# A change to a kernel

A Trainium2 kernel in raw Bass. Each change is traced through the code before it is run; then its result is given, and at the end why.

## The inputs

The reference program's inputs, by name, type and shape:

~~~text
x: float32 [8, 512, 256]
ctx_1024: float32 [8, 512, 256]
L0_xattn_Wq: float32 [256, 256]
L0_xattn_bq: float32 [256]
L0_xattn_Wk: float32 [256, 256]
L0_xattn_bk: float32 [256]
L0_xattn_Wv: float32 [256, 256]
L0_xattn_bv: float32 [256]
L0_xattn_Wo: float32 [256, 256]
L0_xattn_bo: float32 [256]
L0_ffn_W1: float32 [8, 1024, 256]
L0_ffn_b1: float32 [8, 1024]
L0_ffn_W2: float32 [8, 256, 1024]
L0_ffn_b2: float32 [8, 256]
~~~

## The kernel

This version passes the check below. Parts that the changes do not touch are left out, as marked.

~~~python
from contextlib import ExitStack
import concourse.bass as bass
from concourse import mybir
F32 = mybir.dt.float32
F32R = mybir.dt.float32r
ALU = mybir.AluOpType
ACT = mybir.ActivationFunctionType
AX = mybir.AxisListType
P = 128
B = 8
S = 512
D = 256
H = 16
HD = D // H
INTER = 1024
C = S // P
F = D // P
OC = INTER // P
QUADS = H // 4
UNITS = QUADS * 16
# ... lines 21 to 23 left out
SCALE = float(HD) ** -0.5
SLOTS = ((0, 0), (1, 0), (0, 1), (1, 1))
ZROW, MROW = 64, 96
# ... lines 27 to 32 stand in the diff
FIRST_ORDER = ((1, 0), (0, 0), (1, 1), (0, 1))
FIRST_BANKS = (0, 4, 1, 5)
# ... lines 35 to 37 left out
LAST_WO_UNITS, LAST_WO_BANKS = (59, 60, 61, 63), (4, 5, 6, 1)
LAST_SUMS_BANK, LAST_INV_BANK = 2, 3
LAST_YT_BANKS = (4, 5)
LAST_Z_BANKS = (0, 3, 7, 2)
def xattn_ffn(nc, x, ctxT, wqT, bq, wkT, bk, wvT, bv, woT, bo, w1, b1, w2T, b2, out):
    with ExitStack() as stack:
        def sb(name, shape, dt=F32):
            return stack.enter_context(nc.sbuf_tensor(name, shape, dt))
        def pb(name):
            return stack.enter_context(nc.psum_tensor(name, [P, S], F32))
        def sem(name):
            return stack.enter_context(nc.semaphore(name))
        ident = sb("ident", [P, P])
        ones = sb("ones", [P, P])
        pick = sb("pick", [P, 4, 2])
# ... lines 53 to 73 stand in the diff
        rstd = [sb(f"rstd{i}", [P, C]) for i in range(2)]
        shift = [sb(f"shift{i}", [P, C]) for i in range(2)]
        hi = sb("hi", [P, 2, 2, S], F32R)
        lo = sb("lo", [P, 2, 2, S], F32R)
        qs = sb("qs", [P, H, S], F32R)
        ks = sb("ks", [P, H, S], F32R)
        v_nat = sb("v_nat", [P, C, D])
# ... lines 81 to 84 left out
        probs = [sb(f"probs{i}", [P, 4, S]) for i in range(2)]
        even_ctx = sb("even_ctx", [P, S])
        even_sum = sb("even_sum", [P, S])
        pair_ctx = sb("pair_ctx", [P, S])
        odd_sum = sb("odd_sum", [P, S])
# ... lines 90 to 108 stand in the diff
        misc = [pb("misc0"), pb("misc1")]
        misc += st_bank + nat_bank + [pv_bank]
        const_qk = sem("const_qk")
        const_in = sem("const_in")
        x_loaded = sem("x_loaded")
        ctx_loaded = sem("ctx_loaded")
        ffn_loaded = sem("ffn_loaded")
        stacked = [sem(f"stacked{g}") for g in range(QUADS)]
# ... lines 117 to 120 left out
        stored = sem("stored")
# ... lines 122 to 124 left out
        act_set = sem("act_set")
# ... lines 126 to 130 left out
        qk_done = sem("qk_done")
        v_done = sem("v_done")
        wo_done = sem("wo_done")
        b2_done = sem("b2_done")
        yT_done = sem("yT_done")
        z_done = sem("z_done")
        w21_done = sem("w21_done")
        exp_done = sem("exp_done")
# ... lines 139 to 144 stand in the diff
        b2_ready = sem("b2_ready")
        w21_first = sem("w21_first")
        w21_ready = sem("w21_ready")
# ... lines 148 to 154 left out
        y_ready = sem("y_ready")
        out_ready = sem("out_ready")
        stat_done = [sem("xstat_done"), sem("ystat_done")]
        aggr_done = [sem("xaggr_done"), sem("yaggr_done")]
        root_step = [sem("xroot_step"), sem("yroot_step")]
        rstd_ready = [sem("xrstd_ready"), sem("yrstd_ready")]
# ... lines 161 to 167 stand in the diff
        b2_part_ready = sem("b2_part_ready")
# ... lines 169 to 173 left out
        last_attn = sem("last_attn")
# ... lines 175 to 181 stand in the diff
        def nat_of(n):
            return nat_bank[n % NATS if n < UNITS - 1 else 1]
        def nats_of(b, u, post, prep):
            if not post and FIRST_LEAD + 2 * u < u + LEAD:
                return [(b, FIRST_LEAD + 2 * u + i) for i in range(2)]
            n = u + LEAD
            if n < UNITS:
# ... lines 189 to 195 stand in the diff
        def wait_apart(eng, s, value):
            wait(eng, s, value)
            if not isinstance(value, int):
                eng.sem_inc(passed[eng.engine], 1)
        def turns(eng, turn):
# ... lines 201 to 204 left out
            turn(B - 2, True, True, False)
            turn(B - 1, True, False, False)
        block = stack.enter_context(nc.Block())
        @block.sync
        def _(sp):
            def load_x(b):
# ... lines 211 to 216 stand in the diff
                sp.dma_start(b1_in[:, :], b1[b].rearrange("(p o) -> p o", o=OC)).then_inc(ffn_loaded, 16)
                sp.dma_start(b2_in[:, :], b2[b].rearrange("(a d) -> a d", a=1)).then_inc(ffn_loaded, 16)
            def stack_quad(b, g, blocks_done=(3, 4)):
                wait_apart(sp, lo_ready, 4 * b + blocks_done[g // 2])
                wait_apart(sp, st_done, UNITS * (b - 1) + 16 * g + 16)
                rows = slice(64 * (g % 2), 64 * (g % 2) + 64)
                for s, halves in enumerate(SLOTS):
                    for which, dst in ((0, qs), (1, ks)):
                        src = (hi, lo)[halves[which]]
                        sp.dma_start(dst[16 * s:16 * s + 16, 4 * g:4 * g + 4, :].bitcast(F32),
                                     src[rows, which, g // 2, :].bitcast(F32)).then_inc(stacked[g], 16)
            def store_max(b, g):
                wait_apart(sp, max_ready, 4 * b + g + 1)
                wait_apart(sp, st_done, UNITS * (b - 1) + 16 * g + 16)
                for r, src in enumerate((max_hi, max_lo)):
                    dst = qs[MROW + r:MROW + r + 1, 4 * g:4 * g + 4, :].bitcast(F32)
                    sp.dma_start(dst.rearrange("a h (c t) -> a (h c) t", c=C),
                                 src[:, :].bitcast(F32)).then_inc(max_rows, 16)
# ... lines 235 to 241 stand in the diff
                wait_apart(sp, odd_copied, n + 1)
# ... lines 243 to 245 left out
            def save_inverse(b, pair):
                n = 2 * b + pair
# ... lines 248 to 259 left out
            def turn(b, post, prep, load):
# ... lines 261 to 263 left out
                store_max(b, 1)
                if post:
# ... lines 266 to 269 left out
                    load_ffn(b)
# ... lines 271 to 276 stand in the diff
                store_max(b, 3)
                if post:
# ... lines 279 to 318 stand in the diff
            sp.wait_ge(stored, 32 * B)
        @block.tensor
        def _(pe):
            mm = nc.tensor.matmul
# ... lines 323 to 338 left out
            def pv(b, n):
                g, kc = n // 4, n % 4
                if kc == 0:
                    wait(pe, v_stacked, 4 * b + g + 1)
                    pair = 2 * b + g // 2
                    if g % 2:
                        wait(pe, even_out, pair + 1)
                    else:
                        wait(pe, odd_out, pair)
                wait(pe, exp_done, UNITS * b + 4 * n + 4)
                for j in range(4):
                    last = mm(pv_bank[32 * j:32 * j + 32, :], vs[:, kc, 4 * g + j, :],
# ... lines 351 to 356 stand in the diff
                                               normed[:, c, f * P:(f + 1) * P], ident[:, :])
                last.then_inc(done, 1)
            def xT(b, f, bank):
                wait(pe, norm_ready[0], 4 * b + 4)
                transposeT(bank, f, xT_done)
            def yT(b, f, bank):
                wait(pe, norm_ready[1], 4 * b + 4)
                transposeT(bank, f, yT_done)
            def maxT(b, g, bank):
                wait(pe, max_done, UNITS * b + 16 * g + 16)
                nc.tensor.transpose(misc[bank][0:16, 0:P], neg_max[:, g % 2, :],
# ... lines 368 to 404 stand in the diff
                f, o = n // OC, n % OC
                if n == 0:
                    wait(pe, ffn_loaded, 64 * (b + 1))
                last = mm(misc[bank][:, 0:D], w1_in[:, o, f * P:(f + 1) * P], w2_in[:, o, :],
                          start=(o == 0), stop=(o == OC - 1))
                if o == OC - 1:
                    last.then_inc(w21_done, 1)
            def jobs(b, u, post, prep):
# ... lines 413 to 480 left out
                if u in W21_UNITS[1]:
                    n = W21_UNITS[1].index(u)
                    if n == 0:
                        wait(pe, out_ready, 2 * b - 1 if post else 0)
                        wait(pe, max_ready, 4 * b + 4)
                    w21_part(b, OC + n, 0)
                if not prep and u in LAST_WO_UNITS:
                    c = LAST_WO_UNITS.index(u)
                    if c == 0:
# ... lines 490 to 497 stand in the diff
                    maxT(b + 1, 0, 1)
            def turn(b, post, prep, load):
                for u in range(UNITS):
                    st(b, u)
                    for row, n in nats_of(b, u, post, prep):
                        nat(row, n)
                    if u % 4 == 2:
                        if u > 4:
                            pv(b, u // 4 - 1)
# ... lines 507 to 514 stand in the diff
            pe.wait_ge(pool_set, 3)
# ... lines 516 to 526 stand in the diff
            for n in range(OC):
# ... lines 528 to 539 left out
            pe.wait_ge(exp_done, UNITS * B)
            for c in range(C):
                last = mm(misc[LAST_SUMS_BANK][:, 8 * c:8 * c + 8], odd_sum[:, c * P:(c + 1) * P],
                          pick[:, :, :].rearrange("p j t -> p (j t)"), start=True, stop=True)
            last.then_inc(last_sums, 1)
            pe.wait_ge(last_recip, 1)
            for c in range(C):
                last = mm(misc[LAST_INV_BANK][:, c * P:(c + 1) * P],
                          even_sum[:, c * P:(c + 1) * P], ident[:, :], start=True, stop=True)
# ... lines 549 to 556 stand in the diff
            for c in range(C):
                mm(misc[LAST_Z_BANKS[c]][:, 0:D], ones[:, :], b2_part[:, 0, :], start=True, stop=False)
            pe.wait_ge(norm_ready[1], 4 * LAST + 2)
            pe.wait_ge(last_norm, 2)
            for f in range(F):
                transposeT(LAST_YT_BANKS[f], f, yT_done)
# ... lines 563 to 571 stand in the diff
            def exp(b, u):
# ... lines 573 to 576 left out
                act.activation(probs[kc % 2][:, j, :], st_bank[u % 2][:, :], ACT.Exp).then_inc(exp_done, 1)
            def xT_copy(b, f, bank):
# ... lines 579 to 590 stand in the diff
                for g in (2 * m, 2 * m + 1):
                    wait(act, stacked[g], 128 * b)
                act.activation(hi[:, which, m, :], misc[bank][:, :], ACT.Identity,
                               bias=bqk[:, which, m:m + 1]).then_inc(hi_ready, 1)
            def even_quad(b, pair):
                n = 2 * b + pair
                wait(act, pv_done, 16 * b + 8 * pair + 4)
                wait(act, odd_out, n)
                wait(act, sums_in, 32 * n)
                act.activation(even_sum[:, :], pv_bank[:, :], ACT.Copy).then_inc(even_out, 1)
            def mask_even(b, pair):
                n = 2 * b + pair
                wait(act, even_out, n + 1)
                act.activation(even_ctx[:, :], even_sum[:, :], ACT.Copy,
                               scale=half_lo[:, 0:1]).then_inc(even_masked, 1)
# ... lines 606 to 610 left out
            def normalise(which, b, src, c0, c1):
                wait(act, rstd_ready[which], b + 1)
                for c in range(c0, c1):
                    act.activation(normed[:, c, :], src[:, c, :], ACT.Identity, bias=shift[which][:, c:c + 1],
                                   scale=rstd[which][:, c:c + 1]).then_inc(norm_ready[which], 1)
            def b2_copy(b):
                wait(act, b2_done, b + 1)
                wait(act, yb_ready, b)
                act.activation(b2_all[:, :], misc[0][:, 0:D], ACT.Copy).then_inc(b2_ready, 1)
            def w21_copy_first(b):
                wait(act, w21_done, 2 * b + 1)
                wait(act, w21_ready, b)
                act.activation(w21_half[:, :], misc[1][:, 0:D], ACT.Copy).then_inc(w21_first, 1)
# ... lines 624 to 632 stand in the diff
                    if post:
# ... lines 634 to 637 left out
                    if prep:
                        if u == 6:
                            wait(act, xT_done, 2 * (b + 1))
                            wait(act, yT_done, 2 * (b - 1) if post else 0)
# ... lines 642 to 653 left out
                    if not prep and u == 57:
                        wait(act, sums_in, 32 * (2 * b + 1))
                        act.activation(odd_sum[:, :], even_sum[:, :], ACT.Copy,
                                       scale=half_hi[:, 0:1]).then_inc(last_even, 1)
                    if post:
                        if u == 32:
                            b2_copy(b - 1)
                        if u == 33:
                            wait(act, xT_done, 2 * (b + 2) if prep else 0)
                            wait(act, yT_done, 2 * (b - 1))
                        if u in (33, 34):
                            normalise(1, b - 1, y, 2 * (u - 33), 2 * (u - 33) + 2)
                        if u == 37:
                            yT_copy(b - 1, 0, 0, prep)
                    if u == 35:
                        odd_quad(b, 0)
                    if post and u == 38:
# ... lines 671 to 694 stand in the diff
                g = n // 16
# ... lines 696 to 700 left out
            def max_halves(b, g, bank):
                wait(dve, maxT_done, 4 * b + g + 1)
                wait(dve, max_rows, 32 * (4 * b + g))
                dve.tensor_copy(max_hi[:, :], misc[bank][0:16, 0:P]).then_inc(maxhi_ready, 1)
# ... lines 705 to 707 left out
            def statistics(which, b, src, c0, c1):
                wait(dve, aggr_done[which], 4 * b)
                for c in range(c0, c1):
                    dve.bn_stats(stats[which][:, c, :], src[:, c, :]).then_inc(stat_done[which], 1)
            def aggregate(which, b):
                wait(dve, stat_done[which], 4 * b + 4)
                wait_apart(dve, norm_ready[which], 4 * b)
                for c in range(C):
                    dve.bn_aggr(mean_var[which][:, c, :], stats[which][:, c, :]).then_inc(aggr_done[which], 1)
            def lo_half(b, i, bank, order=QK_ORDER):
                which, m = order[i]
                wait(dve, hi_ready, 4 * b + i + 1)
# ... lines 720 to 730 stand in the diff
                wait(dve, odd_copied, n + 1)
                wait(dve, even_masked, n + 1)
                wait(dve, attn_ready, n)
                dve.scalar_tensor_tensor(pair_ctx[:, :], pv_bank[:, :], half_hi[:, 0:1], even_ctx[:, :],
                                         ALU.mult, ALU.add).then_inc(odd_out, 1)
            def invert(b, pair):
                n = 2 * b + pair
                wait_apart(dve, sums_in, 32 * n + 32)
                wait_apart(dve, inv_saved, 32 * n)
                dve.reciprocal(inv_small[:, :], sums[:, :]).then_inc(recip_ready, 1)
# ... lines 741 to 760 stand in the diff
                        row_max(row, n)
                    u0, row = (0, b + 1) if not post else (None, None)
                    if u >= 56 and load:
                        u0, row = 56, b + 2
                    if u0 is not None:
                        if u == u0:
                            wait(dve, x_loaded, 16 * (row + 1))
                        if u in (u0, u0 + 1):
                            c = 2 * (u - u0)
                            statistics(0, row, x_in, c, c + 2)
                        if u == u0 + 2:
                            aggregate(0, row)
                    if post:
                        if u == 3:
                            odd_quad(b - 1, 1)
                        if u == 11:
# ... lines 777 to 784 stand in the diff
                    if u == 24:
                        max_halves(b, 2, 0)
                    if post:
                        if u in (26, 29):
                            half = (u - 26) // 3
                            y_half(b - 1, half, 1 - half)
# ... lines 791 to 796 left out
                    if post and u in (46, 50):
                        half = (u - 46) // 4
# ... lines 799 to 806 left out
            halves = ident[:, :].rearrange("p (j h d) -> p h j d", j=4, h=2)
            dve.tensor_reduce(half_lo[:, :], halves[:, 0], AX.XY, ALU.add).then_inc(dve_set, 1)
            dve.tensor_reduce(half_hi[:, :], halves[:, 1], AX.XY, ALU.add).then_inc(dve_set, 1)
            dve.wait_ge(x_loaded, 16)
            statistics(0, 0, x_in, 0, 4)
            aggregate(0, 0)
# ... lines 813 to 823 stand in the diff
                row_max(0, n)
# ... lines 825 to 827 left out
            dve.wait_ge(pv_done, 16 * B)
            dve.wait_ge(last_even, 1)
            dve.scalar_tensor_tensor(odd_sum[:, :], pv_bank[:, :], half_lo[:, 0:1], odd_sum[:, :],
                                     ALU.mult, ALU.add).then_inc(last_comb, 1)
            dve.wait_ge(even_masked, 2 * B)
# ... lines 833 to 838 stand in the diff
            dve.wait_ge(recip_ready, 2 * B)
            dve.tensor_copy(even_sum[:, :].rearrange("p (k i) -> p k i", i=HD),
                            inv_small[:, :].unsqueeze(2).to_broadcast([P, 32, HD])).then_inc(last_recip, 1)
# ... lines 842 to 856 stand in the diff
            aggregate(1, LAST)
            dve.wait_ge(rstd_ready[1], B)
            dve.wait_ge(yT_done, 2 * LAST)
# ... lines 860 to 872 stand in the diff
        def _(pool):
            def inverse_root(which, b):
                wait(pool, aggr_done[which], 4 * b + 4)
                wait_apart(pool, norm_ready[which], 4 * b)
                pool.tensor_scalar(var_eps[which][:, :], mean_var[which][:, :, 1], EPS, None,
                                   ALU.add).then_inc(root_step[which], 1)
                wait(pool, root_step[which], 3 * b + 1)
                pool.tensor_tensor(rstd[which][:, :], var_eps[which][:, :], neg_half[:, :],
                                   ALU.pow).then_inc(root_step[which], 1)
# ... lines 882 to 885 left out
                pool.tensor_scalar(shift[which][:, :], shift[which][:, :], -1.0, None,
                                   ALU.mult).then_inc(rstd_ready[which], 1)
# ... lines 888 to 894 left out
            def divide(b, pair):
# ... lines 896 to 931 stand in the diff
                if prep:
                    inverse_root(0, b + 1)
                if post:
                    v_stack(b, 3)
                    divide(b - 1, 1)
# ... lines 937 to 952 stand in the diff
            pool.affine_select(out=ident[:, :], in_=ident[:, :], compare_op=ALU.not_equal, fill=1.0, base=0,
# ... lines 954 to 962 left out
            pool.wait_ge(rows_set, 3)
# ... lines 964 to 972 stand in the diff
    import numpy as np
# ... lines 974 to 1003 left out
~~~

## The check

Each version is built for the chip and then run in the instruction-level simulator with its race detector on. The run must end, and the outputs must be finite and agree with the reference within bounds. A version can fail by a data race, a semaphore race, a deadlock, NaN or inf, wrong values, a read of memory that it has not written, or a refusal by the build. The simulator fills memory that was never written with NaN and refuses most reads of bytes that still belong to an earlier tile.

## Change 1, to the kernel above

~~~diff
--- before.py
+++ after.py
@@ -27,6 +27,9 @@
 KN, KS = MROW, MROW + 2
 NATS = 3
 LAST = B - 1
+B2_STEPS = 11
+WQ, WK, WV, WO = range(4)
+ATTN_SPLIT = 56
 QK_ORDER = ((1, 0), (1, 1), (0, 0), (0, 1))
 QK_UNITS = (8, 9, 15, 16, 17, 19, 20, 21)
 QK_BANKS = (0, 1, 0, 1)
@@ -53,21 +56,19 @@
         half_lo = sb("half_lo", [P, 1])
         half_hi = sb("half_hi", [P, 1])
         neg_half = sb("neg_half", [P, C])
-        wq_in = sb("wq_in", [P, F, D])
-        wq = sb("wq", [P, F, D])
-        wk = sb("wk", [P, F, D])
-        wv = sb("wv", [P, F, D])
-        wo = sb("wo", [P, F, D])
+        w_hi = sb("w_hi", [P, 4, F, D], F32R)
+        w_lo = sb("w_lo", [P, 4, F, D], F32R)
         bq_in = sb("bq_in", [P, 2])
         bqk = sb("bqk", [P, 2, 2])
-        bv_all = sb("bv_all", [P, 2, D])
+        bv_all = sb("bv_all", [P, 1, D])
         bo_all = sb("bo_all", [P, D])
         x_in = sb("x_in", [P, C, D])
-        x_bo_next = sb("x_bo_next", [P, C, D])
-        x_bo = sb("x_bo", [P, C, D])
+        ctx_hi = sb("ctx_hi", [P, F, S], F32R)
+        ctx_lo = sb("ctx_lo", [P, F, S], F32R)
         ctx_in = sb("ctx_in", [P, F, S])
         normed = sb("normed", [P, C, D])
-        normedT = sb("normedT", [P, F, S])
+        normedT_hi = sb("normedT_hi", [P, F, S], F32R)
+        normedT_lo = sb("normedT_lo", [P, F, S], F32R)
         stats = [sb(f"stats{i}", [P, C, 6]) for i in range(2)]
         mean_var = [sb(f"mean_var{i}", [P, C, 2]) for i in range(2)]
         var_eps = [sb(f"var_eps{i}", [P, C]) for i in range(2)]
@@ -90,19 +91,20 @@
         sums = sb("sums", [P, 32])
         inv_small = sb("inv_small", [P, 32])
         inv_sum = sb("inv_sum", [P, S])
-        attnT = sb("attnT", [P, 2, S])
+        attnT_hi = sb("attnT_hi", [P, 2, S], F32R)
+        attnT_lo = sb("attnT_lo", [P, 2, S], F32R)
         y = sb("y", [P, C, D])
-        y_b = sb("y_b", [P, C, D])
-        res = sb("res", [P, C, D])
         w1_in = sb("w1_in", [P, OC, D])
         w2_in = sb("w2_in", [P, OC, D])
         b1_in = sb("b1_in", [P, OC])
         b2_in = sb("b2_in", [1, D])
-        b2_part = sb("b2_part", [P, OC, D])
+        b2_part = sb("b2_part", [P, 5, D])
         b2_all = sb("b2_all", [P, D])
         w21_half = sb("w21_half", [P, D])
-        w21 = sb("w21", [P, F, D])
+        w21_hi = sb("w21_hi", [P, F, D], F32R)
+        w21_lo = sb("w21_lo", [P, F, D], F32R)
         inv_dram = nc.dram_tensor("inv_dram", (4, 2, S), F32, kind="Internal").ap()
+        w_in = probs[0][:, :, :].rearrange("p w (f d) -> p w f d", f=F)
         st_bank = [pb("st0"), pb("st1")]
         nat_bank = [pb(f"nat{i}") for i in range(NATS)]
         pv_bank = pb("pv")
@@ -139,6 +141,13 @@
         xT_ready = sem("xT_ready")
         yT_ready = sem("yT_ready")
         hi_ready = sem("hi_ready")
+        xT_hi = sem("xT_hi")
+        yT_hi = sem("yT_hi")
+        ctx_hi_ready = sem("ctx_hi_ready")
+        attn_hi_ready = sem("attn_hi_ready")
+        w21_hi_ready = sem("w21_hi_ready")
+        w_hi_ready = sem("w_hi_ready")
+        w_ready = sem("w_ready")
         even_out = sem("even_out")
         even_masked = sem("even_masked")
         odd_copied = sem("odd_copied")
@@ -161,7 +170,9 @@
         norm_ready = [sem("xnorm_ready"), sem("ynorm_ready")]
         v_stacked = sem("v_stacked")
         attn_ready = sem("attn_ready")
-        xbo_next_ready = sem("xbo_next_ready")
+        ctx_ready = sem("ctx_ready")
+        divided = sem("divided")
+        y_loaded = sem("y_loaded")
         xbo_ready = sem("xbo_ready")
         yb_ready = sem("yb_ready")
         b2_step = sem("b2_step")
@@ -175,7 +186,6 @@
         last_wo = sem("last_wo")
         last_y = sem("last_y")
         last_norm = sem("last_norm")
-        last_yT = sem("last_yT")
         last_z = sem("last_z")
         passed = {e.engine: sem(f"passed_{n}") for e, n in
                   ((nc.sync, "sp"), (nc.vector, "dve"), (nc.gpsimd, "pool"))}
@@ -189,7 +199,7 @@
                 return [(b, n)]
             return [(b + 1, n - UNITS)] if prep else []
         CONSTS_QK = 4 * 16
-        CONSTS = 5 * 16
+        CONSTS = 4 * 16
         def wait(eng, s, value):
             if not (isinstance(value, int) and value <= 0):
                 eng.wait_ge(s, value)
@@ -211,6 +221,9 @@
                 sp.dma_start(x_in[:, :, :], x[b].rearrange("(p c) d -> p c d", c=C)).then_inc(x_loaded, 16)
             def load_ctx(b):
                 sp.dma_start(ctx_in[:, :, :], ctxT[b].rearrange("f p s -> p f s")).then_inc(ctx_loaded, 16)
+            def load_y(b):
+                wait_apart(sp, stored, 32 * b)
+                sp.dma_start(y[:, :, :], x[b].rearrange("(p c) d -> p c d", c=C)).then_inc(y_loaded, 16)
             def load_ffn(b):
                 sp.dma_start(w1_in[:, :, :], w1[b].rearrange("(p o) d -> p o d", o=OC)).then_inc(ffn_loaded, 16)
                 sp.dma_start(w2_in[:, :, :], w2T[b].rearrange("(p o) d -> p o d", o=OC)).then_inc(ffn_loaded, 16)
@@ -235,7 +248,7 @@
             def store_out(b, half):
                 wait_apart(sp, out_ready, 2 * b + half + 1)
                 sp.dma_start(out[b].rearrange("(p c) d -> p c d", c=C)[:, 2 * half:2 * half + 2, :],
-                             res[:, 2 * half:2 * half + 2, :]).then_inc(stored, 16)
+                             y[:, 2 * half:2 * half + 2, :]).then_inc(stored, 16)
             def gather_sums(b, pair):
                 n = 2 * b + pair
                 wait_apart(sp, even_out, n + 1)
@@ -271,6 +284,12 @@
                 if prep:
                     stack_quad(b + 1, 0)
                 store_max(b, 2)
+                if load:
+                    wait_apart(sp, norm_ready[0], 4 * (b + 2))
+                    load_x(b + 2)
+                    wait_apart(sp, v_done, 2 * (b + 2))
+                    wait_apart(sp, qk_done, 4 * (b + 2))
+                    load_ctx(b + 2)
                 if prep:
                     stack_quad(b + 1, 1)
                 gather_sums(b, 0)
@@ -279,40 +298,34 @@
                     store_out(b - 1, 0)
                     store_out(b - 1, 1)
                 save_inverse(b, 0)
-                if load:
-                    wait_apart(sp, norm_ready[0], 4 * (b + 2))
-                    wait_apart(sp, xbo_next_ready, b + 2)
-                    load_x(b + 2)
                 spread_inverse(b, 0)
-                if load:
-                    wait_apart(sp, v_done, 2 * (b + 2))
-                    wait_apart(sp, qk_done, 4 * (b + 2))
-                    load_ctx(b + 2)
+                load_y(b)
                 if prep:
                     stack_quad(b + 1, 2)
                     store_max(b + 1, 0)
+            def load_w(which, src, done):
+                sp.dma_start(w_in[:, which], src.rearrange("(f p) d -> p f d", p=P)).then_inc(done, 16)
             load_x(0)
-            sp.dma_start(wk[:, :, :], wkT.rearrange("(f p) d -> p f d", p=P)).then_inc(const_qk, 16)
+            load_ctx(0)
+            load_w(WK, wkT, const_qk)
             sp.dma_start(bqk[:, 1, :], bk).then_inc(const_qk, 16)
-            load_ctx(0)
-            sp.dma_start(wq_in[:, :, :], wqT.rearrange("(f p) d -> p f d", p=P)).then_inc(const_qk, 16)
+            load_w(WQ, wqT, const_qk)
             sp.dma_start(bq_in[:, :], bq).then_inc(const_qk, 16)
-            sp.dma_start(wv[:, :, :], wvT.rearrange("(f p) d -> p f d", p=P)).then_inc(const_in, 16)
-            for i in range(2):
-                sp.dma_start(bv_all[:, i, :], bv.partition_broadcast(P)).then_inc(const_in, 16)
+            load_w(WV, wvT, const_in)
+            sp.dma_start(bv_all[:, 0, :], bv.partition_broadcast(P)).then_inc(const_in, 16)
             sp.dma_start(bo_all[:, :], bo.partition_broadcast(P)).then_inc(const_in, 16)
-            sp.dma_start(wo[:, :, :], woT.rearrange("(f p) d -> p f d", p=P)).then_inc(const_in, 16)
+            load_w(WO, woT, const_in)
             load_ffn(0)
-            for g in range(QUADS - 1):
+            for g in range(QUADS):
+                if g == 2:
+                    sp.wait_ge(norm_ready[0], 4)
+                    load_x(1)
+                    sp.wait_ge(v_done, 2)
+                    sp.wait_ge(qk_done, 4)
+                    load_ctx(1)
+                if g == 3:
+                    store_max(0, 0)
                 stack_quad(0, g, (2, 4))
-            store_max(0, 0)
-            stack_quad(0, QUADS - 1)
-            sp.wait_ge(norm_ready[0], 4)
-            sp.wait_ge(xbo_next_ready, 1)
-            load_x(1)
-            sp.wait_ge(v_done, 2)
-            sp.wait_ge(qk_done, 4)
-            load_ctx(1)
             turns(sp, turn)
             store_out(LAST, 0)
             store_out(LAST, 1)
@@ -351,6 +364,13 @@
                               probs[n % 2][:, j, :], start=(kc == 0), stop=(kc == 3),
                               tile_position=(0, 32 * j), skip_group_check=True)
                 last.then_inc(pv_done, 1)
+            def product(dst, left, right, start=True, stop=True):
+                for n, (i, j) in enumerate(((0, 0), (1, 0), (0, 1))):
+                    last = mm(dst, left[i], right[j], start=start and n == 0, stop=stop and n == 2)
+                return last
+            def halves(pair, *index):
+                return [t[index] for t in pair]
+            ALL = slice(None)
             def transposeT(bank, f, done):
                 for c in range(C):
                     last = nc.tensor.transpose(misc[bank][:, c * P:(c + 1) * P],
@@ -368,37 +388,42 @@
                                     ident[:, :]).then_inc(maxT_done, 1)
             def qk(b, i, bank, f, order=QK_ORDER):
                 which, m = order[i]
-                src, w = (normedT, wq) if which == 0 else (ctx_in, wk)
-                last = mm(misc[bank][:, :], w[:, f, m * P:(m + 1) * P], src[:, f, :],
-                          start=(f == 0), stop=(f == F - 1))
+                src, w = ((normedT_hi, normedT_lo), WQ) if which == 0 else ((ctx_hi, ctx_lo), WK)
+                last = product(misc[bank][:, :], halves((w_hi, w_lo), ALL, w, f, slice(m * P, (m + 1) * P)),
+                               halves(src, ALL, f, ALL), start=(f == 0), stop=(f == F - 1))
                 if f == F - 1:
                     last.then_inc(qk_done, 1)
             def v(b, c, bank):
                 if c == 0:
-                    wait(pe, ctx_loaded, 16 * (b + 1))
+                    wait(pe, ctx_ready, b + 1)
                 for f in range(F):
-                    last = mm(misc[bank][:, (c % 2) * D:(c % 2 + 1) * D], ctx_in[:, f, c * P:(c + 1) * P],
-                              wv[:, f, :], start=(f == 0), stop=(f == F - 1))
+                    last = product(misc[bank][:, (c % 2) * D:(c % 2 + 1) * D],
+                                   halves((ctx_hi, ctx_lo), ALL, f, slice(c * P, (c + 1) * P)),
+                                   halves((w_hi, w_lo), ALL, WV, f, ALL), start=(f == 0), stop=(f == F - 1))
                 if c % 2:
                     last.then_inc(v_done, 1)
+            def wo_part(dst, c, f):
+                return product(dst, halves((attnT_hi, attnT_lo), ALL, f, slice(c * P, (c + 1) * P)),
+                               halves((w_hi, w_lo), ALL, WO, f, ALL), start=(f == 0), stop=(f == F - 1))
             def wo_(b, c, bank):
                 if c == 0:
                     wait(pe, attn_ready, 2 * b + 2)
                 for f in range(F):
-                    last = mm(misc[bank][:, (c % 2) * D:(c % 2 + 1) * D], attnT[:, f, c * P:(c + 1) * P],
-                              wo[:, f, :], start=(f == 0), stop=(f == F - 1))
+                    last = wo_part(misc[bank][:, (c % 2) * D:(c % 2 + 1) * D], c, f)
                 if c % 2:
                     last.then_inc(wo_done, 1)
             def b2sum(b, bank):
                 wait(pe, b2_part_ready, b + 1)
                 mm(misc[bank][:, 0:D], ones[:, :], b2_part[:, 0, :], start=True, stop=True).then_inc(b2_done, 1)
+            def z_part(dst, c, f, start):
+                return product(dst, halves((normedT_hi, normedT_lo), ALL, f, slice(c * P, (c + 1) * P)),
+                               halves((w21_hi, w21_lo), ALL, f, ALL), start=start, stop=(f == F - 1))
             def z(b, c, bank):
                 if c == 0:
                     wait(pe, yT_ready, 2 * b + 2)
                     wait(pe, w21_ready, b + 1)
                 for f in range(F):
-                    last = mm(misc[bank][:, (c % 2) * D:(c % 2 + 1) * D], normedT[:, f, c * P:(c + 1) * P],
-                              w21[:, f, :], start=(f == 0), stop=(f == F - 1))
+                    last = z_part(misc[bank][:, (c % 2) * D:(c % 2 + 1) * D], c, f, f == 0)
                 if c % 2:
                     last.then_inc(z_done, 1)
             def w21_part(b, n, bank):
@@ -490,8 +515,7 @@
                         wait(pe, attn_ready, 2 * b + 1)
                         wait(pe, max_done, UNITS * B)
                         wait(pe, out_ready, 2 * b)
-                    mm(misc[LAST_WO_BANKS[c]][:, 0:D], attnT[:, 0, c * P:(c + 1) * P], wo[:, 0, :],
-                       start=True, stop=False)
+                    wo_part(misc[LAST_WO_BANKS[c]][:, 0:D], c, 0)
                 if u == 54 and prep:
                     wait(pe, out_ready, 2 * b if post else 0)
                     wait(pe, w21_first, b + 1)
@@ -507,8 +531,8 @@
                         elif post:
                             pv(b - 1, 15)
                     jobs(b, u, post, prep)
-            pe.wait_ge(const_qk, CONSTS_QK)
-            pe.wait_ge(ctx_loaded, 16)
+            pe.wait_ge(ctx_ready, 1)
+            pe.wait_ge(w_ready, 1)
             for i in (0,):
                 for f in range(F):
                     qk(0, i, FIRST_BANKS[i], f, FIRST_ORDER)
@@ -516,11 +540,11 @@
             xT(0, 0, 2)
             xT(0, 1, 3)
             pe.wait_ge(xT_ready, 2)
-            pe.wait_ge(act_set, 1)
+            pe.wait_ge(w_ready, 2)
             for i in (1, 2, 3):
                 for f in range(F):
                     qk(0, i, FIRST_BANKS[i], f, FIRST_ORDER)
-            pe.wait_ge(const_in, CONSTS)
+            pe.wait_ge(w_ready, 4)
             for c in range(C):
                 v(0, c, 6 + c // 2)
             pe.wait_ge(lo_ready, 4)
@@ -549,8 +573,7 @@
             last.then_inc(last_inv, 1)
             pe.wait_ge(last_attn, 1)
             for c in range(C):
-                mm(misc[LAST_WO_BANKS[c]][:, 0:D], attnT[:, 1, c * P:(c + 1) * P], wo[:, 1, :],
-                   start=False, stop=True).then_inc(last_wo, 1)
+                wo_part(misc[LAST_WO_BANKS[c]][:, 0:D], c, 1).then_inc(last_wo, 1)
             pe.wait_ge(b2_part_ready, B)
             pe.wait_ge(w21_ready, B)
             pe.wait_ge(odd_out, 2 * B)
@@ -563,9 +586,8 @@
             for c in range(C):
                 for f in range(F):
                     if c == 0:
-                        pe.wait_ge((yT_ready, last_yT)[f], (2 * LAST + 1, 1)[f])
-                    last = mm(misc[LAST_Z_BANKS[c]][:, 0:D], normedT[:, f, c * P:(c + 1) * P], w21[:, f, :],
-                              start=False, stop=(f == F - 1))
+                        pe.wait_ge(yT_ready, 2 * LAST + f + 1)
+                    last = z_part(misc[LAST_Z_BANKS[c]][:, 0:D], c, f, False)
                 last.then_inc(last_z, 1)
         @block.scalar
         def _(act):
@@ -579,12 +601,12 @@
                 wait(act, xT_done, 2 * b + f + 1)
                 wait(act, z_done, 2 * (b - 2))
                 wait(act, qk_done, 4 * b)
-                act.activation(normedT[:, f, :], misc[bank][:, :], ACT.Copy).then_inc(xT_ready, 1)
+                act.activation(normedT_hi[:, f, :], misc[bank][:, :], ACT.Copy).then_inc(xT_hi, 1)
             def yT_copy(b, f, bank, prep):
                 wait(act, yT_done, 2 * b + f + 1)
                 wait(act, qk_done, 4 * (b + 2) if prep else 0)
                 wait(act, z_done, 2 * b)
-                act.activation(normedT[:, f, :], misc[bank][:, :], ACT.Copy).then_inc(yT_ready, 1)
+                act.activation(normedT_hi[:, f, :], misc[bank][:, :], ACT.Copy).then_inc(yT_hi, 1)
             def hi_half(b, i, bank, order=QK_ORDER):
                 which, m = order[i]
                 wait(act, qk_done, 4 * b + i + 1)
@@ -624,9 +646,19 @@
             def w21_copy(b):
                 wait(act, z_done, 2 * b)
                 wait(act, w21_first, b + 1)
-                act.activation(w21[:, 0, :], w21_half[:, :], ACT.Copy)
+                act.activation(w21_hi[:, 0, :], w21_half[:, :], ACT.Copy).then_inc(w21_hi_ready, 1)
                 wait(act, w21_done, 2 * b + 2)
-                act.activation(w21[:, 1, :], misc[0][:, 0:D], ACT.Copy).then_inc(w21_ready, 1)
+                act.activation(w21_hi[:, 1, :], misc[0][:, 0:D], ACT.Copy).then_inc(w21_hi_ready, 1)
+            def ctx_split(b):
+                wait(act, ctx_loaded, 16 * (b + 1))
+                wait(act, v_done, 2 * b)
+                wait(act, qk_done, 4 * b)
+                act.activation(ctx_hi[:, :, :], ctx_in[:, :, :], ACT.Copy).then_inc(ctx_hi_ready, 1)
+            def attn_split(b, pair):
+                n = 2 * b + pair
+                wait(act, divided, n + 1)
+                wait(act, wo_done, 2 * b)
+                act.activation(attnT_hi[:, pair, :], pair_ctx[:, :], ACT.Copy).then_inc(attn_hi_ready, 1)
             def turn(b, post, prep, load):
                 for u in range(UNITS):
                     exp(b, u)
@@ -671,24 +703,39 @@
                         w21_copy_first(b)
                     if post and u == 41:
                         yT_copy(b - 1, 1, 1, prep)
+                    if post and u == 21:
+                        attn_split(b - 1, 1)
+                    if load and u == 43:
+                        ctx_split(b + 2)
+                    if u == ATTN_SPLIT:
+                        attn_split(b, 0)
             act.wait_ge(const_qk, CONSTS_QK)
-            act.activation(wq[:, :, :], wq_in[:, :, :], ACT.Copy, scale=SCALE).then_inc(act_set, 1)
+            act.activation(w_hi[:, WK], w_in[:, WK], ACT.Copy).then_inc(w_hi_ready, 1)
+            ctx_split(0)
+            act.activation(w_hi[:, WQ], w_in[:, WQ], ACT.Copy, scale=SCALE).then_inc(w_hi_ready, 1)
             act.activation(bqk[:, 0, :], bq_in[:, :], ACT.Copy, scale=SCALE).then_inc(act_set, 1)
-            act.wait_ge(x_loaded, 16)
             normalise(0, 0, x_in, 0, C)
+            act.wait_ge(act_set, 1)
             hi_half(0, 0, FIRST_BANKS[0], FIRST_ORDER)
             xT_copy(0, 0, 2)
             xT_copy(0, 1, 3)
-            act.wait_ge(act_set, 2)
+            act.wait_ge(const_in, CONSTS)
+            for w in (WV, WO):
+                act.activation(w_hi[:, w], w_in[:, w], ACT.Copy).then_inc(w_hi_ready, 1)
             for i in (1, 2, 3):
                 hi_half(0, i, FIRST_BANKS[i], FIRST_ORDER)
             w21_copy_first(0)
             act.wait_ge(dve_set, 4)
+            act.wait_ge(w_ready, 4)
+            act.wait_ge(ctx_loaded, 32)
+            ctx_split(1)
             turns(act, turn)
             w21_copy(LAST)
+            attn_split(LAST, 1)
             act.wait_ge(yT_done, 2 * LAST)
             normalise(1, LAST, y, 0, 2)
-            yT_copy(LAST, 0, LAST_YT_BANKS[0], False)
+            for f in range(F):
+                yT_copy(LAST, f, LAST_YT_BANKS[f], False)
         @block.vector
         def _(dve):
             def row_max(b, n):
@@ -720,11 +767,32 @@
                 dve.scalar_tensor_tensor(lo[:, which, m, :], misc[bank][:, :], bqk[:, which, m:m + 1],
                                          hi[:, which, m, :].bitcast(F32), ALU.add,
                                          ALU.subtract).then_inc(lo_ready, 1)
+            def rest(dst, src, hi_part, done):
+                dve.tensor_tensor(dst, src, hi_part.bitcast(F32), ALU.subtract).then_inc(done, 1)
+            def xT_rest(b, f, bank):
+                wait(dve, xT_hi, 2 * b + f + 1)
+                wait(dve, qk_done, 4 * b)
+                wait(dve, z_done, 2 * (b - 2))
+                rest(normedT_lo[:, f, :], misc[bank][:, :], normedT_hi[:, f, :], xT_ready)
+            def yT_rest(b, f, bank, prep):
+                wait(dve, yT_hi, 2 * b + f + 1)
+                wait(dve, qk_done, 4 * (b + 2) if prep else 0)
+                wait(dve, z_done, 2 * b)
+                rest(normedT_lo[:, f, :], misc[bank][:, :], normedT_hi[:, f, :], yT_ready)
+            def w21_rest(b):
+                wait(dve, w21_hi_ready, 2 * b + 2)
+                wait(dve, z_done, 2 * b)
+                dve.tensor_tensor(w21_lo[:, 0, :], w21_half[:, :], w21_hi[:, 0, :].bitcast(F32), ALU.subtract)
+                rest(w21_lo[:, 1, :], misc[0][:, 0:D], w21_hi[:, 1, :], w21_ready)
+            def w_rest(w):
+                wait(dve, w_hi_ready, (WK, WQ, WV, WO).index(w) + 1)
+                dve.scalar_tensor_tensor(w_lo[:, w], w_in[:, w], SCALE if w == WQ else 1.0,
+                                         w_hi[:, w].bitcast(F32), ALU.mult, ALU.subtract).then_inc(w_ready, 1)
             def v_copy(b, half, bank):
                 wait(dve, v_done, 2 * b + half + 1)
                 wait(dve, v_stacked, 4 * b)
                 dve.tensor_tensor(v_nat[:, 2 * half:2 * half + 2, :],
-                                  misc[bank][:, :].rearrange("p (c d) -> p c d", c=2), bv_all[:, :, :],
+                                  misc[bank][:, :].rearrange("p (c d) -> p c d", c=2), bv_all[:, :, :].to_broadcast([P, 2, D]),
                                   ALU.add).then_inc(v_ready, 1)
             def odd_quad(b, pair):
                 n = 2 * b + pair
@@ -741,20 +809,17 @@
             def y_half(b, half, bank):
                 wait(dve, wo_done, 2 * b + half + 1)
                 wait(dve, xbo_ready, b + 1)
-                wait(dve, yb_ready, b)
-                wait(dve, norm_ready[1], 4 * b)
                 dve.tensor_tensor(y[:, 2 * half:2 * half + 2, :],
                                   misc[bank][:, :].rearrange("p (c d) -> p c d", c=2),
-                                  x_bo[:, 2 * half:2 * half + 2, :], ALU.add).then_inc(y_ready, 1)
+                                  y[:, 2 * half:2 * half + 2, :], ALU.add).then_inc(y_ready, 1)
                 wait(dve, y_ready, 2 * b + half + 1)
                 statistics(1, b, y, 2 * half, 2 * half + 2)
             def out_half(b, half, bank):
                 wait(dve, z_done, 2 * b + half + 1)
                 wait(dve, yb_ready, b + 1)
-                wait(dve, stored, 32 * b)
-                dve.tensor_tensor(res[:, 2 * half:2 * half + 2, :],
+                dve.tensor_tensor(y[:, 2 * half:2 * half + 2, :],
                                   misc[bank][:, :].rearrange("p (c d) -> p c d", c=2),
-                                  y_b[:, 2 * half:2 * half + 2, :], ALU.add).then_inc(out_ready, 1)
+                                  y[:, 2 * half:2 * half + 2, :], ALU.add).then_inc(out_ready, 1)
             def turn(b, post, prep, load):
                 for u in range(UNITS):
                     for row, n in nats_of(b, u, post, prep):
@@ -777,8 +842,15 @@
                             invert(b - 1, 1)
                     if prep and u in (4, 6):
                         v_copy(b + 1, (u - 4) // 2, (6 - u) // 2)
+                    if post and u == 2:
+                        w21_rest(b - 1)
                     if u == 8:
                         max_halves(b, 1, 1)
+                    if prep and u in (13, 14):
+                        xT_rest(b + 1, u - 13, 14 - u)
+                    if post and u in (38, 42):
+                        f = (u - 38) // 4
+                        yT_rest(b - 1, f, f, prep)
                     if prep and u in HALF_UNITS:
                         i = HALF_UNITS.index(u)
                         lo_half(b + 1, i, QK_BANKS[i])
@@ -813,11 +885,18 @@
             dve.tensor_copy(pick[:, :, 0], halves[:, 1, :, 0])
             dve.tensor_copy(pick[:, :, 1], halves[:, 0, :, 0]).then_inc(dve_set, 1)
             dve.memset(ks[ZROW:MROW, 8:H, :].bitcast(F32), 0.0).then_inc(dve_set, 1)
-            dve.wait_ge(act_set, 2)
-            dve.wait_ge(const_qk, CONSTS_QK)
-            for i in range(4):
+            w_rest(WK)
+            dve.wait_ge(ctx_hi_ready, 1)
+            rest(ctx_lo[:, :, :], ctx_in[:, :, :], ctx_hi[:, :, :], ctx_ready)
+            w_rest(WQ)
+            dve.wait_ge(act_set, 1)
+            lo_half(0, 0, FIRST_BANKS[0], FIRST_ORDER)
+            for f in range(F):
+                xT_rest(0, f, 2 + f)
+            w_rest(WV)
+            w_rest(WO)
+            for i in (1, 2, 3):
                 lo_half(0, i, FIRST_BANKS[i], FIRST_ORDER)
-            dve.wait_ge(const_in, CONSTS)
             v_copy(0, 0, 6)
             v_copy(0, 1, 7)
             for n in range(FIRST_LEAD):
@@ -833,6 +912,7 @@
             dve.wait_ge(attn_ready, 2 * LAST + 1)
             dve.scalar_tensor_tensor(pair_ctx[:, :], pv_bank[:, :], half_hi[:, 0:1], even_ctx[:, :],
                                      ALU.mult, ALU.add).then_inc(odd_out, 1)
+            w21_rest(LAST)
             dve.wait_ge(last_sums, 1)
             dve.wait_ge(inv_saved, 32 * (2 * LAST + 1))
             dve.reciprocal(inv_small[:, :], misc[LAST_SUMS_BANK][:, 0:32]).then_inc(recip_ready, 1)
@@ -842,15 +922,15 @@
             dve.wait_ge(last_inv, 1)
             dve.wait_ge(odd_out, 2 * B)
             dve.wait_ge(wo_done, 2 * LAST)
-            dve.tensor_tensor(attnT[:, 1, :], pair_ctx[:, :], misc[LAST_INV_BANK][:, :],
-                              ALU.mult).then_inc(last_attn, 1)
+            dve.tensor_tensor(pair_ctx[:, :], pair_ctx[:, :], misc[LAST_INV_BANK][:, :],
+                              ALU.mult).then_inc(divided, 1)
+            dve.wait_ge(attn_hi_ready, 2 * B)
+            rest(attnT_lo[:, 1, :], pair_ctx[:, :], attnT_hi[:, 1, :], last_attn)
             dve.wait_ge(xbo_ready, B)
-            dve.wait_ge(yb_ready, LAST)
-            dve.wait_ge(norm_ready[1], 4 * LAST)
             dve.wait_ge(aggr_done[1], 4 * LAST)
             for c in range(C):
                 dve.wait_ge(last_wo, c + 1)
-                dve.tensor_tensor(y[:, c, :], misc[LAST_WO_BANKS[c]][:, 0:D], x_bo[:, c, :],
+                dve.tensor_tensor(y[:, c, :], misc[LAST_WO_BANKS[c]][:, 0:D], y[:, c, :],
                                   ALU.add).then_inc(last_y, 1)
                 dve.wait_ge(last_y, c + 1)
                 dve.bn_stats(stats[1][:, c, :], y[:, c, :]).then_inc(stat_done[1], 1)
@@ -860,13 +940,11 @@
             for c in (2, 3):
                 dve.tensor_scalar(normed[:, c, :], y[:, c, :], rstd[1][:, c:c + 1], shift[1][:, c:c + 1],
                                   ALU.mult, ALU.add).then_inc(last_norm, 1)
-            dve.wait_ge(yT_done, 2 * B)
-            dve.wait_ge(z_done, 2 * LAST)
-            dve.tensor_copy(normedT[:, 1, :], misc[LAST_YT_BANKS[1]][:, :]).then_inc(last_yT, 1)
-            dve.wait_ge(stored, 32 * LAST)
+            for f in range(F):
+                yT_rest(LAST, f, LAST_YT_BANKS[f], False)
             for c in range(C):
                 dve.wait_ge(last_z, c + 1)
-                last = dve.tensor_tensor(res[:, c, :], misc[LAST_Z_BANKS[c]][:, 0:D], y[:, c, :], ALU.add)
+                last = dve.tensor_tensor(y[:, c, :], misc[LAST_Z_BANKS[c]][:, 0:D], y[:, c, :], ALU.add)
                 if c % 2:
                     last.then_inc(out_ready, 1)
         @block.gpsimd
@@ -896,36 +974,45 @@
                 n = 2 * b + pair
                 wait(pool, inv_ready, 16 * n + 16)
                 wait(pool, odd_out, n + 1)
-                wait(pool, wo_done, 2 * b)
-                pool.tensor_tensor(attnT[:, pair, :], pair_ctx[:, :], inv_sum[:, :],
-                                   ALU.mult).then_inc(attn_ready, 1)
-            def keep_next(b):
-                wait(pool, x_loaded, 16 * (b + 1))
-                wait(pool, xbo_ready, b)
+                pool.tensor_tensor(pair_ctx[:, :], pair_ctx[:, :], inv_sum[:, :], ALU.mult).then_inc(divided, 1)
+            def attn_rest(b, pair):
+                n = 2 * b + pair
+                wait(pool, attn_hi_ready, n + 1)
+                pool.tensor_tensor(attnT_lo[:, pair, :], pair_ctx[:, :], attnT_hi[:, pair, :].bitcast(F32),
+                                   ALU.subtract).then_inc(attn_ready, 1)
+            def ctx_rest(b):
+                wait(pool, ctx_hi_ready, b + 1)
+                pool.tensor_tensor(ctx_lo[:, :, :], ctx_in[:, :, :], ctx_hi[:, :, :].bitcast(F32),
+                                   ALU.subtract).then_inc(ctx_ready, 1)
+            def add_bo(b):
+                wait(pool, y_loaded, 16 * (b + 1))
                 for c in range(C):
-                    last = pool.tensor_tensor(x_bo_next[:, c, :], x_in[:, c, :], bo_all[:, :], ALU.add)
-                last.then_inc(xbo_next_ready, 1)
-            def keep(b):
-                wait(pool, xbo_next_ready, b + 1)
-                wait_apart(pool, y_ready, 2 * b)
-                pool.tensor_copy(x_bo[:, :, :], x_bo_next[:, :, :]).then_inc(xbo_ready, 1)
+                    last = pool.tensor_tensor(y[:, c, :], y[:, c, :], bo_all[:, :], ALU.add)
+                last.then_inc(xbo_ready, 1)
             def add_b2(b):
-                wait(pool, y_ready, 2 * b + 2)
+                wait(pool, norm_ready[1], 4 * b + 4)
                 wait(pool, b2_ready, b + 1)
-                wait(pool, out_ready, 2 * b)
                 for c in range(C):
-                    last = pool.tensor_tensor(y_b[:, c, :], y[:, c, :], b2_all[:, :], ALU.add)
+                    last = pool.tensor_tensor(y[:, c, :], y[:, c, :], b2_all[:, :], ALU.add)
                 last.then_inc(yb_ready, 1)
             def b2_parts(b):
                 wait(pool, ffn_loaded, 64 * (b + 1))
                 wait(pool, b2_done, b)
-                pool.tensor_tensor(b2_part[:, :, :], w2_in[:, :, :], b1_in[:, :].unsqueeze(2).to_broadcast([P, OC, D]),
+                pool.tensor_tensor(b2_part[:, 0:4, :], w2_in[:, 0:4, :],
+                                   b1_in[:, 0:4].unsqueeze(2).to_broadcast([P, 4, D]),
                                    ALU.mult).then_inc(b2_step, 1)
-                for k, width in enumerate((4, 2, 1)):
-                    wait(pool, b2_step, 4 * b + k + 1)
+                for k in range(4):
+                    wait(pool, b2_step, B2_STEPS * b + 2 * k + 1)
+                    pool.tensor_tensor(b2_part[:, 4, :], w2_in[:, 4 + k, :],
+                                       b1_in[:, 4 + k:5 + k].to_broadcast([P, D]), ALU.mult).then_inc(b2_step, 1)
+                    wait(pool, b2_step, B2_STEPS * b + 2 * k + 2)
+                    pool.tensor_tensor(b2_part[:, k, :], b2_part[:, k, :], b2_part[:, 4, :],
+                                       ALU.add).then_inc(b2_step, 1)
+                for k, width in enumerate((2, 1)):
+                    wait(pool, b2_step, B2_STEPS * b + k + 9)
                     pool.tensor_tensor(b2_part[:, 0:width, :], b2_part[:, 0:width, :],
                                        b2_part[:, width:2 * width, :], ALU.add).then_inc(b2_step, 1)
-                wait(pool, b2_step, 4 * b + 4)
+                wait(pool, b2_step, B2_STEPS * b + B2_STEPS)
                 pool.tensor_tensor(b2_part[0:1, 0, :], b2_part[0:1, 0, :], b2_in[:, :],
                                    ALU.add).then_inc(b2_part_ready, 1)
             def turn(b, post, prep, load):
@@ -937,16 +1024,19 @@
                 if prep:
                     v_stack(b + 1, 0)
                 if post:
+                    attn_rest(b - 1, 1)
                     inverse_root(1, b - 1)
                     add_b2(b - 1)
-                keep(b)
                 if prep:
                     v_stack(b + 1, 1)
-                    keep_next(b + 1)
+                if load:
+                    ctx_rest(b + 2)
                 divide(b, 0)
                 b2_parts(b)
+                attn_rest(b, 0)
                 if prep:
                     v_stack(b + 1, 2)
+                add_bo(b)
             pool.memset(ident[:, :], 0.0).then_inc(pool_set, 1)
             pool.memset(neg_half[:, :], -0.5).then_inc(pool_set, 1)
             pool.wait_ge(pool_set, 1)
@@ -964,9 +1054,9 @@
             pool.memset(ks[MROW:KS, :, :].bitcast(F32), 1.0).then_inc(rows_set, 1)
             pool.wait_ge(rows_set, 4)
             pool.wait_ge(const_in, CONSTS)
-            keep_next(0)
             for g in range(QUADS):
                 v_stack(0, g)
+            ctx_rest(1)
             turns(pool, turn)
             inverse_root(1, LAST)
 def kernel(**inputs):
~~~

### Trace

1. Hunks in diff order.
 - Constants: `B2_STEPS`, weight indices, `ATTN_SPLIT`.
 - Buffers: weights become `w_hi`/`w_lo` F32R. `ctx`, `normedT`, `attnT` and `w21` gain hi/lo pairs. `x_bo`, `x_bo_next`, `y_b` and `res` go. `b2_part` shrinks to 5 slots. `w_in` aliases `probs[0]`.
 - Semaphores: new `xT_hi`, `yT_hi`, `ctx_hi_ready`, `attn_hi_ready`, `w21_hi_ready`, `w_hi_ready`, `w_ready`, `ctx_ready`, `divided`, `y_loaded`. `last_yT` and `xbo_next_ready` go. `CONSTS` is 64.
 - SP: `load_y`, stores from `y`, earlier `load_x`/`load_ctx`, new startup order.
 - PE: `product`, used by `qk`, `v`, `wo_part` and `z_part`; new waits.
 - ACT: hi copies, `ctx_split`, `attn_split`.
 - DVE: `rest` and its users; `y_half`/`out_half` in place; tail.
 - Pool: `divide` in place, `attn_rest`, `ctx_rest`, `add_bo`, `add_b2`, an 11-step `b2_parts`.

2. Space, per partition. Weights 16384-10240 = +6144; `bv_all` -1024; `x_bo` pair -8192; `ctx` pair +8192; `normedT` +4096; `attnT` +4096; `y_b` and `res` -8192; `b2_part` -3072; `w21` +2048. Net +4096. Printed buffers: `qs`+`ks` 65536, `hi`+`lo` 16384, weights 16384, `probs` 16384, `w1_in`+`w2_in` 16384, `ctx_*` 12288, `normed*` 12288, `x_in`+`y`+`v_nat` 12288, `even_ctx`..`odd_sum` 8192, `inv_sum` 2048, `attnT_*` 8192, `b2_part` 5120, `w21_*` 4096, D-wide rows (`bv_all`, `bo_all`, `b2_in`, `b2_all`, `w21_half`) 5120, `ident`+`ones` 1024, small tensors about 750. Sum about 202478. Lines 81-84 are hidden; if `vs` is [P,4,16,32] it takes 8192, and the max buffers about 1152, giving about 211800. The Trainium skill's SBUF page leaves about 208 KiB = 212992 usable. It fits by about 1.2 KB, with the hidden shapes inferred.

3. Does `w_in` collide with exp's writes to `probs[0]`? ACT runs `act.wait_ge(w_ready, 4)` before `turns`. The fourth `w_ready` comes from `w_rest(WO)`, the last DVE reader, and ACT's own reads precede it. `w_hi_ready` rises WK, WQ, WV, WO, matching `.index(w) + 1`. `const_qk` receives four DMAs = 64 and `const_in` wv, bv, bo, wo = 64. Closed.

4. Startup cycle? ACT: WK hi, `ctx_split(0)`, WQ hi, bias, normalise, `hi_half(0,0)`, `xT_copy` twice, then WV/WO. DVE follows: WK, ctx rest, WQ, `lo_half` 0, `xT_rest` twice, WV, WO. PE needs `ctx_ready` 1 and `w_ready` 1, then `xT_ready` 2 and `w_ready` 2, then `w_ready` 4. Nothing points backwards. SP stacks g=0,1 on `lo_ready` 2 (FIRST_ORDER gives m=0 for its first two). `load_ctx(1)` waits for `v_done` 2, which needs no stacking. `ctx_split(1)` then gets `ctx_loaded` 32, and Pool's `ctx_rest(1)` follows.

5. Is `act_set` still right? Only the bias activation increments it visibly; ACT and DVE wait for 1, so neither waits for an absent second increment. Removing ACT's `x_loaded` wait leaves normalise ordered through `rstd_ready`, aggregation, and DVE's `x_loaded` wait.

6. Can `load_ctx(b+2)` overwrite a `ctx_in` still read by Pool? It waits `v_done` 2(b+2); `v(b+1)` waited `ctx_ready` b+2, raised by `ctx_rest(b+1)`. `ctx_hi` is rewritten only after `v_done` 2(b+2) and `qk_done` 4(b+2), and `ctx_lo` follows through `ctx_hi_ready`. For b=0 the values are 4 and 8. Closed.

7. The life of `y`, row b. `load_y(b)` waits `stored` 32b; `add_bo` waits `y_loaded` 16(b+1); `y_half` waits `xbo_ready` b+1; ACT normalises; `add_b2` waits `norm_ready[1]` 4b+4; `out_half` waits `yb_ready` b+1; `store_out` waits `out_ready`. For b=0 the stored wait is skipped and nothing earlier used `y`. For b=7 the load needs 224, from row 6. The dropped `yb_ready`/`norm_ready` waits are implied by this chain. The last row omits `add_b2`, but its z bank starts with `b2_part` through `ones`, so the bias is added once. The final write to `y[:, c]` follows `last_z`, which follows normalisation.

8. `pair_ctx` now has four accessors. `divide` writes and raises `divided`; `attn_split` reads; `attn_rest` reads and raises `attn_ready`. `odd_quad` overwrites only after `wait(dve, attn_ready, n)`. Row 7 pair 1: DVE first waited `attn_ready` 15, which implies `divided` 15, so its increment to 16 is ordered after Pool's.

9. Does the longer attention chain deadlock? `attn_split(b,0)` at ACT u=56 needs Pool's `divide(b,0)`, behind `ctx_rest(b+2)` (ACT u=43) and SP's `spread_inverse`. SP first stores row b-1, whose `out_half` runs at DVE u=46 and 50, fed by yT copies at 37/41 and rests at 38/42. All precede 56. `attn_split(b-1,1)` at u=21 needs DVE u=3 and 11 and Pool's `divide(b-1,1)`. `attn_rest(b-1,1)` sits behind `v_stack(b+1,0)`, whose quad 0 readers end with `pv(b,3)` at PE u=18; the unit of `wo_` is hidden, though `y_half` consumes it at u=26. `LAST_WO_UNITS` starts at 59, after 56. No printed cycle.

10. SP's moved wait `qk_done` 4(b+2) comes after `store_max(b,2)`, which needs DVE u=24, while QK_UNITS end at 21. `gather_sums(b,0)` needs pv 7 at u=34. Closed.

11. Is each bank protected while DVE reads it second? `xT_ready`, `yT_ready`, `w21_ready` are now raised by the DVE reader, two, two and one per row as before. `z` waits `yT_ready` and `w21_ready`; `w21_copy_first` waits `w21_ready` b before rewriting `w21_half`. Lines 413-480 hold PE's other bank waits; one that leaned on ACT order rather than these counts would now be open. Those lines are left out.

12. `yT_rest(b-1)` waits only `qk_done` 4(b+1), although qk of row b+1 also read `normedT`. The `yT_hi` wait implies `yT_done`, from PE transposes issued after that qk; the tensor engine page says MATMULs complete in program order. Covered, provided the hidden PE order is qk first.

13. `b2_parts`: 1 + 8 + 2 = 11 increments. The k loop waits 1,2 / 3,4 / 5,6 / 7,8; the folds wait 9 and 10; the last waits 11. Slot 4 is rewritten only after its add. All eight products are summed once.

14. Accumulation: `product` starts on n=0 and stops on n=2. `wo_part(c,0)` leaves the group open and `wo_part(c,1)` ends it. The z tail uses start=False onto the b2 matmul. Shapes are 128x128 by 256 or 512 within one bank; both operands are F32R. DVE takes one PSUM input, Pool none. The dropped lo·lo term is tiny. WQ's rest uses `SCALE`, matching its hi.

15. Tail: DVE `w21_rest(LAST)` waits `w21_hi_ready` 16, from ACT after turns. It reads bank 0 before PE's z start, held by `w21_ready` B. `last_attn` follows `attn_hi_ready` 16, which does not need DVE beyond `divided` 16. `yT_rest` on banks 4 and 5 follows `yT_hi`. Closed.

16. The printed lines show no fault. The riskiest new access is the in-place `y` reload, closed by `wait_apart(sp, stored, 32 * b)`. Residual risk lies in hidden bank waits and the tight space. The forecast is a pass.

Verdict before the run: it passes the check (chance of passing: 77 in 100).

### Result

The version passed the check.

## Why change 1 passed

A near version deadlocked:

~~~text
DeadlockException: Deadlock detected!
simulate(): machine quiescent with 5 timeline(s) still parked — deadlock:
  The program has branches, so an instruction said to be still to come may never run.
  Core 0: PE is stuck at I-3501 (EventSemaphore, just before kernel.py:581): w21_ready (Sem146) is 7 and must be >= 8. Everything found on this core that adds to it has run; DVE I-6116 (TensorTensor, kernel.py:771) is the last in program order.
[cut]
~~~

From that version to this one:

~~~diff
--- before.py
+++ after.py
@@ -913,4 +913,5 @@
             dve.scalar_tensor_tensor(pair_ctx[:, :], pv_bank[:, :], half_hi[:, 0:1], even_ctx[:, :],
                                      ALU.mult, ALU.add).then_inc(odd_out, 1)
+            w21_rest(LAST)
             dve.wait_ge(last_sums, 1)
             dve.wait_ge(inv_saved, 32 * (2 * LAST + 1))
~~~

The change moves the increment of `w21_ready` from ACT's `w21_copy` to DVE's `w21_rest`. In a turn, DVE runs it as `if post and u == 2: w21_rest(b - 1)`, so row b-1 is finished in turn b. With B = 8, turns 1 to 7 serve rows 0 to 6 and give seven increments. Row 7 has no later turn. It depends on `w21_rest(LAST)` in DVE's tail, which pairs with ACT's `w21_copy(LAST)`.

The near version lacks exactly that call. PE parks at `pe.wait_ge(w21_ready, B)`, and the message reads `w21_ready (Sem146) is 7 and must be >= 8`. It says everything found that adds to the semaphore has run, the last being a DVE TensorTensor.

In the passing version the call waits for `w21_hi_ready` 16 and `z_done` 14. ACT's two tail copies and row 6's z supply those counts, and neither depends on the blocked PE wait. The call writes both halves of `w21_lo`, then raises the count to 8. The deciding rule comes from the code and the message: a wait on a semaphore raised by 1 at a time needs as many increments as its value.

Before the change, `w21_copy(LAST)` on ACT raised `w21_ready` itself, so DVE needed no tail call.

On a chip. No chip run of this version is shown, and a pass in the simulator leaves that open.

The trace in hindsight. The forecast was right. Step 15 decided it: it places `w21_rest(LAST)` in the tail, gives its wait as `w21_hi_ready` 16 (2·7+2), and names `w21_ready` B. Step 11 gives the one increment per row.

Step 11 is false for one row in "two, two and one per row as before": in the last row the old kernel raised `yT_ready` once and `last_yT` once; it now raises `yT_ready` twice, which `2 * LAST + f + 1` matches.

Step 16 ranked the `y` reload first; the near run broke the `w21` tail instead.

Step 2 guessed hidden shapes, and steps 11 and 12 leaned on hidden PE lines. The pass settles the space and, for this check, the bank waits.

To carry over. When a semaphore's increment moves to another engine whose turn handles the previous row, count the increments for the last row and find the tail call that supplies it.
